# A change to a kernel

A Trainium2 kernel in raw Bass. Each change is traced through the code before it is run; then its result is given, and at the end why.

## The inputs

The reference program's inputs, by name, type and shape:

~~~text
L0_attn_a_x: float32 [8, 512, 128]
L0_attn_a_attn_circuit_params: float32 [16, 8]
L0_attn_a_ffn_circuit_params: float32 [16]
L0_attn_a_w1: float32 [512, 16]
L0_attn_a_b1: float32 [512]
L0_attn_a_w2: float32 [128, 512]
L0_attn_a_b2: float32 [128]
L0_attn_a_gamma1: float32 [128]
L0_attn_a_beta1: float32 [128]
L0_attn_a_gamma2: float32 [128]
L0_attn_a_beta2: float32 [128]
L0_attn_b_wq: float32 [128, 128]
L0_attn_b_wk: float32 [128, 128]
L0_attn_b_wv: float32 [128, 128]
L0_attn_b_wo: float32 [128, 128]
L0_attn_b_rf: float32 [32, 8]
L0_ffn_Wr: float32 [8, 128]
L0_ffn_W1: float32 [8, 128, 512]
L0_ffn_W2: float32 [8, 512, 128]
~~~

## The kernel

This version passes the check below. Parts that the changes do not touch are left out, as marked.

~~~python
import math
from contextlib import ExitStack
import concourse.bass as bass
from concourse import mybir
ALU = mybir.AluOpType
ACT = mybir.ActivationFunctionType
AX = mybir.AxisListType
F32 = mybir.dt.float32
BF16 = mybir.dt.bfloat16
I32 = mybir.dt.int32
P = 128
GT = 4
GN = GT * P
# ... lines 14 to 18 left out
def nth(i, q, k=0, K=1, base=0):
    return i * (2 * K) + (2 * k + q + 1 + base)
# ... lines 21 to 33 left out
class Steps:
    def __init__(self, eng, sem):
        self.eng, self.sem, self.base, self.n, self.i, self.per = eng, sem, 0, 0, 0, 0
    def loop(self, i, per, first=0):
        self.base += self.n - first * per
        self.i, self.per, self.n = i, per, 0
    def end(self, end):
        assert self.n == self.per, ("marks in this loop", self.n, self.per)
        self.base += self.per * end
        self.i, self.per, self.n = 0, 0, 0
# ... lines 44 to 47 left out
    def after(self, token):
        self.eng.wait_ge(self.sem, self.i * self.per + (self.base + token))
def build(nc, x_in, fw1, fb1, fw2, fb2, gamma1, beta1, gamma2, beta2, wq, wk, wv, wo, rf, wr, ew1, ew2, out):
    NTOK, C = x_in.shape
    NT = NTOK // P
    NG = NTOK // GN
    NI = NG // 2
    FF, NQ = fw1.shape
    FC = FF // P
    M, DH = rf.shape
    H = C // DH
# ... lines 59 to 61 left out
    SLOTS = 2
    NPOS = SLOTS * NTOK
    NB = NPOS // GN
    BPE = NB // NE
    NTS = SLOTS * NT
    NHI = NPOS // P
    HPC = P // M
    NJ = H // HPC
    assert C == P and FC == 4 and EC == 4 and NJ == 4 and BPE == 2 and NI == 4 and NTS == 64 and NQ == 16
    xf_dram = nc.dram_tensor("xf_dram", [NTOK, C], F32).ap()
    y_dram = nc.dram_tensor("y_dram", [NPOS, C], F32).ap()
    def rows(ap, first_tile, tiles=GT):
        return ap[bass.ds(first_tile * P, tiles * P), :].rearrange("(t p) c -> p t c", p=P)
    with ExitStack() as ctx:
# ... lines 76 to 79 left out
        def sem(name):
            return ctx.enter_context(nc.semaphore(name))
# ... lines 82 to 85 left out
        iota_lo = sb("iota_lo", [P, P], BF16)
        iota_i = sb("iota_i", [P, P], I32)
        pcol_i = sb("pcol_i", [P, 1], I32)
        pcol = sb("pcol", [P, 1])
# ... lines 90 to 93 left out
        gb = sb("gb", [P, 5, C])
# ... lines 95 to 98 left out
        w2t = sb("w2t", [P, FC, C])
        wr_nat = sb("wr_nat", [NE, C])
        wrt = sb("wrt", [C, NE])
        wqkv_t = sb("wqkv_t", [P, 3, C])
        wot = sb("wot", [P, C])
# ... lines 104 to 109 left out
        ew2_sb = [sb(f"ew2_{s}", [P, EC, C]) for s in range(2)]
        x_all = sb("x_all", [P, NT, C])
        logits = sb("logits", [P, NE, NT])
        def two(name, shape, dt=F32):
            return [sb(f"{name}{q}", shape, dt) for q in range(2)]
        pairs = [two(f"pair{n}_", [P, 2, GT, C]) for n in range(3)]
        def halves(n):
            return [[pairs[n][q][:, h, :, :] for q in range(2)] for h in range(2)]
        (xw, xb), (yt, rt), (x1, x1b) = halves(0), halves(1), halves(2)
# ... lines 119 to 122 left out
        ct = two("ct", [P, GT, C])
        sm = two("sm", [P, GT, C])
# ... lines 125 to 131 left out
        xn = two("xn", [P, GT, C])
        xf = two("xf", [P, GT, C])
# ... lines 134 to 137 left out
        y_idx = two("y_idx", [P, SLOTS, GT], I32)
        y_in = two("y_in", [P, SLOTS, GT, C])
        w_stage = two("w_stage", [P, SLOTS, GT])
        top = sb("top", [P, SLOTS, NT])
        eq = sb("eq", [P, NE, NT])
        order_key = sb("order_key", [P, NE, NT])
        key_max = sb("key_max", [P, NT])
        masked = sb("masked", [P, NE, NT])
        pick = sb("pick", [P, SLOTS, NE, NT])
        picked = sb("picked", [P, NE, NT], BF16)
        first_bonus = sb("first_bonus", [P, NE, NT])
        count_b = sb("count_b", [P, 2, P], BF16)
        posf = sb("posf", [P, NTS])
        posi = sb("posi", [P, 3, NTS], I32)
        hilo = sb("hilo", [P, 2, NTS])
        gate = sb("gate", [P, 3, NT])
        w_slot = sb("w_slot", [P, SLOTS, NT])
        at_pos = sb("at_pos", [P, 2, NHI])
        row_f = sb("row_f", [P, 2, NHI])
        scatter_all = sb("scatter_all", [P, NHI], I32)
        gather_all = sb("gather_all", [P, NHI], I32)
        kfeat = two("kfeat", [P, GT, 2, H * M])
# ... lines 160 to 165 stand in the diff
        sum0, xh, ax = ct[0], sm, ct[1]
        xt = xft
        sq = hid[0][:, 0:2, :].rearrange("p a (b c) -> p (a b) c", c=2 * C)
        v_sb = hid[0][:, 2, :].rearrange("p (t c) -> p t c", t=GT)
        kvt = [hid[0][:, 3, :].rearrange("p (a c) -> p a c", a=4), hid[1][:, 0, :].rearrange("p (a c) -> p a c", a=4)]
# ... lines 171 to 187 left out
        dve_steps = sem("dve_steps")
# ... lines 189 to 201 left out
        ffn_psum = sem("ffn_psum")
        xn_ready, x_kept = sem("xn_ready"), sem("x_kept")
        xf_ready = sem("xf_ready")
        xf_stored = [sem(f"xf_stored{q}") for q in range(2)]
        xf_free = [sem(f"xf_free{q}") for q in range(2)]
# ... lines 207 to 222 stand in the diff
            "attt_psum", "attt", "wo_psum", "xn", "xf", "xft_psum", "xft", "logit_psum", "logit_read", "kept_h", "kept_t", "wo_used")}
        b_xf_stored = [sem(f"att_xf_stored{q}") for q in range(2)]
        b_xf_free = [sem(f"att_xf_free{q}") for q in range(2)]
        eo_stored = [sem(f"eo_stored{s}") for s in range(2)]
        def run_pipeline(eng, work, steps=None, marks=0):
# ... lines 228 to 230 left out
            with eng.Fori(0, (NG - 4) // 2) as i:
                if steps:
                    steps.loop(i, marks)
                for off in (2, 3):
                    work(Batch(i, off), head=True, feat=True, tail=True, late=True)
            if steps:
                steps.end((NG - 4) // 2)
            work(Batch(0, NG - 2), head=True, feat=True, tail=True, late=True)
            work(Batch(0, NG - 1), head=False, feat=True, tail=True, late=True)
# ... lines 240 to 251 stand in the diff
            loads = [(w1_nat[:, :, 0:NQ], fw1.rearrange("(c p) k -> p c k", p=P)),
                     (w2_nat[:, :], fw2), (wr_nat[:, :], wr), (rf_nat[:, :], rf)]
            loads += [(gb[:, n, :], v.partition_broadcast(P)) for n, v in enumerate((gamma1, beta1, gamma2, beta2, fb2))]
            loads += [(w_nat[:, n, :], w) for n, w in enumerate((wq, wk, wv, wo))]
            for q in range(2):
                sp.dma_start(xw[q][:, :, :], rows(x_in, q * GT)).then_inc(x_loaded[q], 16)
            for dst, src in loads:
                sp.dma_start(dst, src).then_inc(weights_in, 16)
            with nc.allow_non_contiguous_dma("b1 lies along the partitions once"):
                sp.dma_start(w1_nat[:, :, NQ:NQ + 1], fb1.rearrange("(c p k) -> p c k", p=P, k=1)).then_inc(weights_in, 16)
            def load_expert(e, s):
                sp.dma_start(ew1_sb[s][:, :], ew1[bass.ds(e, 1), :, :].rearrange("a c f -> c (a f)")).then_inc(ew_loaded[s], 16)
                sp.dma_start(ew2_sb[s][:, :, :], ew2[bass.ds(e, 1), :, :].rearrange("a (k p) c -> p (a k) c", p=P))\
# ... lines 265 to 267 left out
            for q in range(2):
                sp.sem_inc(xf_free[q], 1)
            def store_xf(i, q, run):
                sp.wait_ge(xf_ready, nth(i, q, base=PREP[run]))
                sp.dma_start(rows(xf_dram, (i * 2 + q) * GT), xf[q][:, :, :]).then_inc(xf_stored[q], 16)
            def free_xf(i, q, run):
                sp.wait_ge(xf_stored[q], i * 16 + (16 + run * 16 * NI))
                sp.sem_inc(xf_free[q], 1)
            with sp.Fori(0, NI - 1) as i:
                for q in range(2):
                    sp.wait_ge(x_stats_used, nth(i, q))
                    sp.wait_ge(xb_ready, nth(i, q))
                    sp.dma_start(xw[q][:, :, :], rows(x_in, (i * 2 + q) * GT + 2 * GT)).then_inc(x_loaded[q], 16)
# ... lines 281 to 284 left out
            for q in range(2):
                store_xf(NI - 1, q, 0)
            for q in range(2):
                free_xf(NI - 1, q, 0)
            def experts(run):
                def store_sorted(i, s):
                    sp.wait_ge(eo_ready, nth(i, s))
                    sp.dma_start(rows(y_dram, i * (2 * GT) + s * GT), expert_out[s][:, :, :]).then_inc(eo_stored[s], 16)
                with sp.Fori(0, NE // 2 - 1) as i:
                    for e in range(2):
# ... lines 295 to 297 left out
                        sp.wait_ge(eo_psum, i * 4 + (2 * e + 2 + run * NB))
# ... lines 299 to 302 left out
                            store_sorted(i, s)
                if run == 0:
                    for s in range(2):
                        sp.wait_ge(eo_psum, NB - 2 + 2 * s)
                        load_expert(s, s)
# ... lines 308 to 317 stand in the diff
            with sp.Fori(0, NI) as i:
                for q in range(2):
                    b = Batch(i, q)
                    sp.wait_ge(S["xf"], b.n())
                    sp.dma_start(rows(xf_dram, b.tile()), xf[q][:, :, :]).then_inc(b_xf_stored[q], 16)
# ... lines 323 to 340 stand in the diff
            step = Steps(pool, pool_steps)
            m = [step.mark(g.memset(ident[:, :], 0.0)), step.mark(g.memset(after_tri[:, :], 1.0)),
                 step.mark(g.memset(kv_mask[:, :, :], 1.0)), step.mark(g.memset(head_mask[:, :], 1.0)),
                 step.mark(g.iota(iota_i[:, :], pattern=[[1, P]], base=0, channel_multiplier=0)),
                 step.mark(g.iota(pcol_i[:, :], pattern=[[0, 1]], base=0, channel_multiplier=1))]
# ... lines 346 to 348 left out
            for e in range(NE):
                g.memset(first_bonus[:, e, :], float(NE - e))
# ... lines 351 to 353 left out
            m.append(step.mark(last))
# ... lines 355 to 375 left out
            def tile_bcast(row):
                return gb[:, row, :].unsqueeze(1).broadcast_to([P, GT, C])
            pool.wait_ge(weights_in, 16 * 14)
            with pool.Fori(0, NI) as i:
                inverse_root(lambda q: nth(i, q, 0, A_LN))
                for q in range(2):
                    pool.wait_ge(x_loaded[q], i * 16 + 16)
                    g.tensor_tensor(xb[q][:, :, :], xw[q][:, :, :], tile_bcast(BE2), ALU.add).then_inc(xb_ready, 1)
                inverse_root(lambda q: nth(i, q, 1, A_LN))
                for q in range(2):
                    pool.wait_ge(x1_ready, nth(i, q))
                    g.tensor_tensor(x1b[q][:, :, :], x1[q][:, :, :], tile_bcast(B2), ALU.add).then_inc(x1b_ready, 1)
                inverse_root(lambda q: nth(i, q, 2, A_LN))
                inverse_root(lambda q: nth(i, q, 3, A_LN))
            def experts(run):
                def issue_gather(s):
                    pool.sem_inc(pool_held, 1)
                    for t in range(GT):
                        g.indirect_dma_start(gathered[s][:, t, :], None, xf_dram[:, :],
                                             bass.IndirectOffsetOnAxis(gather_idx[s][:, t:t + 1], 0))\
                            .then_inc(gathered_in[s], 16)
                def issue_scatter(s):
                    pool.sem_inc(pool_held, 1)
# ... lines 399 to 404 stand in the diff
                for s in range(2):
                    g_tok = step.mark(g.tensor_copy(gather_idx[s][:, :], gather_all[:, s * GT:(s + 1) * GT]))
                    step.after(g_tok)
                    issue_gather(s)
                def work(i, s, ahead):
                    if ahead:
                        pool.wait_ge(gt_psum, nth(i, s, base=run * NB))
                        pool.wait_ge(gathered_in[s], i * (16 * GT) + (16 * GT + run * 16 * GT * (NB // 2)))
                        pool.sem_inc(pool_held, 1)
                        tok = step.mark(g.tensor_copy(gather_idx[s][:, :], gather_all[:, bass.ds(i * (2 * GT) + (s + 2) * GT, GT)]))
# ... lines 415 to 418 left out
                    if ahead != "first":
                        pool.wait_ge(scattered[s], i * (16 * GT))
                    pool.sem_inc(pool_held, 1)
                    tok = step.mark(g.tensor_copy(scatter_idx[s][:, :], scatter_all[:, bass.ds(i * (2 * GT) + s * GT, GT)]))
                    step.after(tok)
                    pool.wait_ge(eo_ready, nth(i, s, base=run * NB))
                    issue_scatter(s)
                for s in range(2):
                    work(0, s, "first")
                with pool.Fori(1, NB // 2 - 1) as i:
                    step.loop(i, 2 + 2 * run, 1)
                    for s in range(2):
                        work(i, s, True)
                step.end(NB // 2 - 1)
# ... lines 433 to 435 left out
            position = posi[:, 0, :].rearrange("p (s t) -> p s t", s=SLOTS)
            def y_indices(b):
                pool.sem_inc(pool_held, 1)
                return step.mark(g.tensor_copy(y_idx[b.q][:, :, :], position[:, :, bass.ds(b.tile(), GT)]))
            def y_gather(b, s):
                for t in range(GT):
                    g.indirect_dma_start(y_in[b.q][:, s, t, :], None, y_dram[:, :],
                                         bass.IndirectOffsetOnAxis(y_idx[b.q][:, s, t:t + 1], 0)).then_inc(y_gathered[b.q], 16)
            def inverse_root_of(w, b):
# ... lines 445 to 448 left out
                g.tensor_tensor(shift_w[:, :], neg_w[:, :], rstd_w[:, :], ALU.mult).then_inc(S["rstd_" + w], 1)
# ... lines 450 to 452 left out
            for s in range(SLOTS):
                y_gather(Batch(0, 0), s)
            def attention_step(b, head, feat, tail, late):
                more = head and not (isinstance(b.i, int) and b.off == NG - 2)
# ... lines 457 to 468 left out
                if feat:
                    pool.wait_ge(S["scale"], b.n())
                    pool.sem_inc(pool_held, 1)
                    g.tensor_copy(vk[b.q][:, 1, :, :].rearrange("p t (h d) -> p t h d", h=H),
                                  scl[:, :, H:2 * H].unsqueeze(3).broadcast_to([P, GT, H, DH])).then_inc(S["krep"], 1)
# ... lines 474 to 478 left out
        def _(act):
            a = nc.scalar.activation
            act.wait_ge(consts_ready, 1)
            def transpose_out(i, q, ready, signal, value, psum, dst):
                act.wait_ge(ready, value)
                a(dst, psum, ACT.Copy).then_inc(signal, 1)
            def prepare(i, q, run):
                act.wait_ge(xft_psum, nth(i, q, base=PREP[run]))
                a(xft[q][:, :], TA[q][:, :], ACT.Copy).then_inc(xft_ready, 1)
            def keep(i, q, value):
                act.wait_ge(xn_ready, value)
                a(x_all[:, bass.ds(i * (2 * GT) + q * GT, GT), :], xn[q][:, :, :], ACT.Copy).then_inc(x_kept, 1)
            with act.Fori(0, NI) as i:
                for q in range(2):
                    act.wait_ge(angle_ready, nth(i, q))
                    a(ct[q][:, :, :], rt[q][:, :, :], ACT.Sin, bias=half_pi[:, 0:1], scale=-TWO_PI).then_inc(cos_ready, 1)
                for q in range(2):
                    act.wait_ge(qangle_ready, nth(i, q))
                    a(qc[q][:, :, :], q_ang[q][:, 1, :, :], ACT.Sin, bias=half_pi[:, 0:1], scale=-TWO_PI).then_inc(qcos_ready, 1)
                for q in range(2):
                    act.wait_ge(qt_psum, nth(i, q))
                    a(q_t[q][:, :], TA[q][:, :].bitcast(BF16)[:, 0:GN], ACT.Copy).then_inc(qt_ready, 1)
# ... lines 501 to 503 left out
                        a(hid[q][:, 2 * half:2 * half + 2, :], F[:, 2 * half:2 * half + 2, :], ACT.Relu).then_inc(h_ready, 1)
                for q in range(2):
                    keep(i, q, nth(i, q, base=XN[0]))
                for q in range(2):
                    prepare(i, q, 0)
# ... lines 509 to 514 stand in the diff
                        act.wait_ge(eh_psum, i * 4 + (2 * s + half + 1 + run * 2 * NB))
                        a(hid[s][:, 2 * half:2 * half + 2, :], F[:, 2 * half:2 * half + 2, :], ACT.Gelu).then_inc(eh_ready, 1)
                with act.Fori(0, NB // 2) as i:
                    for s in range(2):
                        work(i, s)
            route(0)
            experts(0)
            def out_of_psum(ready, value, dst, src, signal):
                act.wait_ge(S[ready], value)
                a(dst, src, ACT.Copy).then_inc(S[signal], 1)
            def normalise(w, b, dst, src, signal):
                rstd_w, shift_w = ln[w][4:]
                act.wait_ge(S["rstd_" + w], b.n())
                for t in range(GT):
                    ins = a(dst[:, t, :], src[:, t, :], ACT.Identity, bias=shift_w[:, t:t + 1], scale=rstd_w[:, t:t + 1])
                ins.then_inc(S[signal], 1)
            def attention_step(b, head, feat, tail, late):
                h, t_, l_ = b.plus(1), b.plus(-1), b.plus(-2)
                def unit(u):
                    kind, half, r = u // 2, u % 2, u % 2
                    if kind == 0:
                        dst = [kfeat[b.q][:, 2 * half:2 * half + 2, sc, :] for sc in range(2)]
                    else:
                        dst = [qfeat[b.q][:, sc, 2 * half:2 * half + 2, :] for sc in range(2)]
                    act.wait_ge(S["ang"], b.k(u, 4))
                    a(dst[0], ang[r].rearrange("p (a b) -> p a b", a=2), ACT.Sin, scale=TWO_PI).then_inc(S["sin"], 1)
                    act.wait_ge(S["abs"], b.k(u, 4))
                    a(dst[1], ang_abs[r].rearrange("p (a b) -> p a b", a=2), ACT.Sin, bias=half_pi[:, 0:1], scale=-TWO_PI)\
# ... lines 543 to 545 left out
                if late:
                    normalise("t", l_, xf[l_.q], xn[l_.q], "xf")
                if feat:
                    act.wait_ge(S["nrm"], b.n())
                    a(scl[:, :, :], nrm[:, :, :], ACT.Exp, scale=-0.5).then_inc(S["scale"], 1)
                if tail:
                    act.wait_ge(S["num_psum"], t_.n())
                    a(num_s, T_A[:, :].rearrange("p (t c) -> p t c", t=GT), ACT.Copy)
                    a(den_s, T_B[:, :].rearrange("p (t c) -> p t c", t=GT), ACT.Copy).then_inc(S["num"], 1)
# ... lines 555 to 560 left out
                if late:
                    a(x_all[:, bass.ds(l_.tile(), GT), :], xn[l_.q][:, :, :], ACT.Copy).then_inc(S["kept_t"], 1)
# ... lines 563 to 570 left out
                if head:
                    for t in range(GT):
# ... lines 573 to 576 left out
                        a(sq[:, t, :], bank[:, 0:2 * C], ACT.Square)
                        a(v_sb[:, t, :], bank[:, 2 * C:3 * C], ACT.Copy).then_inc(S["qkv_used"], 1)
                    a(x_all[:, bass.ds(h.tile(), GT), :], xh[h.q][:, :, :], ACT.Copy).then_inc(S["kept_h"], 1)
# ... lines 580 to 585 left out
        def _(dve):
# ... lines 587 to 591 left out
            v.tensor_copy(iota_lo[:, :], iota_i[:, :])
            v.tensor_copy(pcol[:, :], pcol_i[:, :])
            dve.wait_ge(weights_in, 16 * 14)
            v.tensor_copy(rf_rep[:, :, :], rf_nat[:, :].unsqueeze(1).broadcast_to([M, H, DH])).then_inc(setup_dve, 1)
# ... lines 596 to 598 left out
            rest_b = posf[:, 0:FC].unsqueeze(2)
            wn, bn = w1_nat[:, :, 0:NQ], w1_nat[:, :, NQ:NQ + 1]
            k6 = 6 * NQ
            def cols(part, n=NQ):
                return split[:, :, part * NQ:part * NQ + n]
# ... lines 604 to 623 left out
            v.tensor_copy(wqkv_t[:, :, :].rearrange("p a b -> p (a b)"), F[:, 2, 0:3 * C])
            v.tensor_copy(wot[:, :], F[:, 2, 3 * C:4 * C])
            v.tensor_copy(wrt[:, :], F[:, 3, 0:NE])
            v.scalar_tensor_tensor(rf_block[:, :, :], F[:, 3, P:P + M].unsqueeze(1).broadcast_to([P, H, M]), TURN,
                                   head_mask[:, :].unsqueeze(2).broadcast_to([P, H, M]), ALU.mult, ALU.mult)\
# ... lines 629 to 632 left out
            def magnitude(dst, src):
                return v.tensor_scalar(dst.bitcast(I32), src.bitcast(I32), 0x7FFFFFFF, None, ALU.bitwise_and)
            def ln_stats(src, scale):
                tok = [0, 0]
                for q in range(2):
                    for t in range(GT):
                        ins = v.bn_stats(stats[q][:, t, :], src(q)[:, t, :])
# ... lines 640 to 647 left out
                for q in range(2):
                    step.after(tok2[q])
                    v.tensor_scalar(var[q][:, :], mv[q][:, :, 1], EPS, scale, ALU.add, ALU.mult).then_inc(var_ready, 1)
            def normalise(dst, src, rstd_value):
                last = []
                for q in range(2):
                    dve.wait_ge(rstd_ready, rstd_value(q))
                    for t in range(GT):
                        ins = v.tensor_scalar(dst(q)[:, t, :], src(q)[:, t, :], mv[q][:, t, 0:1], rstd[q][:, t:t + 1],
# ... lines 657 to 659 left out
            def scale_shift(mid, dst, src, gamma_row, shift, rstd_value):
                toks, last = [], []
                for q in range(2):
                    for t in range(GT):
                        ins = v.scalar_tensor_tensor(mid[q][:, t, :], src[q][:, t, :], mv[q][:, t, 0:1], gb[:, gamma_row, :],
                                                     ALU.subtract, ALU.mult)
                    toks.append(MARK(ins))
                for q in range(2):
                    step.after(toks[q])
                    dve.wait_ge(rstd_ready, rstd_value(q))
                    for t in range(GT):
                        ins = v.scalar_tensor_tensor(dst[q][:, t, :], mid[q][:, t, :], rstd[q][:, t:t + 1], shift(q, t),
# ... lines 672 to 674 left out
            def prepare(i, run, rstd_value):
                ln_stats(lambda q: xn[q], 1.0)
                for q in range(2):
                    dve.wait_ge(xf_free[q], i + (1 + run * NI))
# ... lines 679 to 681 left out
                for q in range(2):
                    dve.wait_ge(logit_psum, nth(i, q, base=PREP[run]))
                    v.tensor_copy(logits[:, :, bass.ds(i * (2 * GT) + q * GT, GT)].rearrange("p e t -> p t e"),
                                  TB[q][:, 0:GT * NE].rearrange("p (t e) -> p t e", e=NE)).then_inc(logit_ready, 1)
            with dve.Fori(0, NI) as i:
                step.loop(i, A_STEPS)
                for q in range(2):
                    dve.wait_ge(x_loaded[q], i * 16 + 16)
                ln_stats(lambda q: xw[q], (2 * math.pi) ** 2)
                last = normalise(lambda q: yt[q], lambda q: xw[q], lambda q: nth(i, q, 0, A_LN))
# ... lines 692 to 694 left out
                for q in range(2):
                    dve.wait_ge(x_stats_used, nth(i, q))
                    tok[q] = MARK(v.tensor_scalar(rt[q][:, :, :], yt[q][:, :, :], ROUND, ROUND, ALU.add, ALU.subtract))
# ... lines 698 to 704 left out
                for q in range(2):
                    dve.wait_ge(cos_ready, nth(i, q))
                for d in range(1, DH):
                    for q in range(2):
                        if d > 1:
                            step.after(tok[q])
                        tok[q] = MARK(v.tensor_tensor(cv[q][:, :, d], cv[q][:, :, d], cv[q][:, :, d - 1], ALU.mult))
                for q in range(2):
                    step.after(tok[q])
                    tok[q] = MARK(v.scalar_tensor_tensor(sm[q][:, :, :], yt[q][:, :, :], 2 * math.pi, ct[q][:, :, :],
                                                         ALU.mult, ALU.add))
                for q in range(2):
                    step.after(tok[q])
                ln_stats(lambda q: sm[q], 1.0)
                last = scale_shift(yt, x1, sm, G1, lambda q, t: gb[:, BE1, :], lambda q: nth(i, q, 1, A_LN))
# ... lines 720 to 722 left out
                for q in range(2):
                    dve.wait_ge(x1_ready, nth(i, q))
                    tok[q] = MARK(v.tensor_scalar(qy[q], x1[q][:, :, 0:NQ], TURN, None, ALU.mult))
                for q in range(2):
                    step.after(tok[q])
                    tok[q] = MARK(v.tensor_scalar(q_ang[q][:, 0, :, :], qy[q], ROUND, ROUND, ALU.add, ALU.subtract))
# ... lines 729 to 734 left out
                for q in range(2):
                    dve.wait_ge(qcos_ready, nth(i, q))
                k = 1
                while k < NQ:
                    for q in range(2):
# ... lines 740 to 743 left out
                        tok[q] = MARK(v.tensor_tensor(b[:, :, 1, :], b[:, :, 1, :],
                                                      b[:, :, 0, k - 1:k].broadcast_to([P, nb, k]), ALU.mult))
                    k *= 2
                def part(q, first, n):
                    return q_split[q][:, :, first * NQ:(first + n) * NQ].rearrange("p t (n k) -> p t n k", n=n)
                def spread(src, n):
                    return src.unsqueeze(2).broadcast_to([P, GT, n, NQ])
                for q in range(2):
                    step.after(tok[q])
                    tok[q] = MARK(v.tensor_copy(part(q, 0, 3), spread(qc[q][:, :, :], 3)))
# ... lines 754 to 756 left out
                for q in range(2):
                    step.after(tok[q])
                    tok[q] = MARK(v.tensor_copy(part(q, 3, 2), spread(q_rest[q][:, 0, :, :], 2)))
# ... lines 760 to 766 left out
                for q in range(2):
                    dve.wait_ge(ffn_psum, nth(i, q))
                    dve.wait_ge(x1b_ready, nth(i, q))
                    tok[q] = MARK(v.tensor_tensor(sm[q][:, :, :].rearrange("p a b -> p (a b)"), TB[q][:, :],
                                                  x1b[q][:, :, :].rearrange("p a b -> p (a b)"), ALU.add))
                for q in range(2):
                    step.after(tok[q])
                ln_stats(lambda q: sm[q], 1.0)
                for q in range(2):
                    dve.wait_ge(xb_ready, nth(i, q))
                last = scale_shift(yt, xn, sm, G2, lambda q, t: xb[q][:, t, :], lambda q: nth(i, q, 2, A_LN))
                for q in range(2):
                    last[q].then_inc(xn_ready, 1)
                for q in range(2):
                    dve.wait_ge(xn_ready, nth(i, q, base=XN[0]))
                prepare(i, 0, lambda q: nth(i, q, 3, A_LN))
            step.end(NI)
            def route(run):
                def chain(ins):
                    step.after(MARK(ins))
                def over_e(ap):
                    return ap.rearrange("p e t -> p t e")
                def tb(ap):
                    return ap.unsqueeze(1).broadcast_to([P, NE, NT])
                if run == 0:
                    dve.wait_ge(logit_ready, nth(NI - 1, 1))
                else:
                    dve.wait_ge(S["logit_read"], NG)
                src = logits
                for s in range(SLOTS):
                    chain(v.tensor_reduce(top[:, s, :], over_e(src[:, :, :]), AX.X, ALU.max))
                    chain(v.tensor_tensor(eq[:, :, :], src[:, :, :], tb(top[:, s, :]), ALU.is_equal))
                    chain(v.tensor_tensor(order_key[:, :, :], eq[:, :, :], first_bonus[:, :, :], ALU.mult))
                    chain(v.tensor_reduce(key_max[:, :], over_e(order_key[:, :, :]), AX.X, ALU.max))
                    chain(v.tensor_tensor(pick[:, s, :, :], order_key[:, :, :], tb(key_max[:, :]), ALU.is_equal))
                    if s == 0:
                        chain(v.scalar_tensor_tensor(masked[:, :, :], pick[:, 0, :, :], -3.0e38, logits[:, :, :],
                                                     ALU.mult, ALU.add))
                        src = masked
                v.tensor_tensor(picked[:, :, :], pick[:, 0, :, :], pick[:, 1, :, :], ALU.add).then_inc(picked_ready, 1)
                v.tensor_tensor(gate[:, 0, :], top[:, 1, :], top[:, 0, :], ALU.subtract).then_inc(gap_ready, 1)
                dve.wait_ge(gap_exp, run + 1)
                chain(v.tensor_scalar(gate[:, 2, :], gate[:, 1, :], 1.0, None, ALU.add))
                chain(v.reciprocal(w_slot[:, 0, :], gate[:, 2, :]))
                MARK(v.tensor_tensor(w_slot[:, 1, :], gate[:, 1, :], w_slot[:, 0, :], ALU.mult))
                dve.wait_ge(count_psum, run + 1)
                for h in range(2):
                    ins = v.tensor_scalar(count_b[:, h, :], ones_row[:, :], TB[0][:, h:h + 1], None, ALU.mult)
                ins.then_inc(count_ready, 1)
                dve.wait_ge(pos_psum, run + 1)
                pos = TA[0][:, 0:NE * NT].rearrange("p (e t) -> p e t", e=NE)
                for s in range(SLOTS):
                    dst = (eq, order_key)[s]
                    chain(v.tensor_tensor(dst[:, :, :], pick[:, s, :, :], pos, ALU.mult))
                    chain(v.tensor_reduce(posf[:, s * NT:(s + 1) * NT], over_e(dst[:, :, :]), AX.X, ALU.add))
# ... lines 822 to 834 stand in the diff
                chain(v.tensor_scalar(row_f[:, 1, :], row_f[:, 0, :], float(NTOK), -float(NTOK), ALU.is_ge, ALU.mult))
                v.tensor_copy(scatter_all[:, :], row_f[:, 0, :])
                v.tensor_tensor(gather_all[:, :], row_f[:, 0, :], row_f[:, 1, :], ALU.add).then_inc(index_ready, 1)
            def experts(run):
                def take_rows(i, s):
                    dve.wait_ge(gt_psum, nth(i, s, base=run * NB))
                    v.tensor_copy(xft[s][:, :], TA[s][:, :]).then_inc(gt_ready, 1)
                def give_rows(i, s, first):
                    dve.wait_ge(eo_psum, nth(i, s, base=run * NB))
                    if not first:
# ... lines 845 to 851 left out
                with dve.Fori(1, NB // 2 - 1) as i:
                    take_rows(i, 1)
                    give_rows(i, 0, False)
                    take_rows(i + 1, 0)
                    give_rows(i, 1, False)
# ... lines 857 to 884 stand in the diff
                h, t_, l_ = b.plus(1), b.plus(-1), b.plus(-2)
                def stats_of(w, src):
                    st, mv_w = ln[w][0:2]
                    for t in range(GT):
                        ins = v.bn_stats(st[:, t, :], src[:, t, :])
# ... lines 890 to 897 left out
                def finish_stats(w, tok):
                    _, mv_w, var_w, neg_w = ln[w][0:4]
                    step.after(tok)
                    v.tensor_scalar(neg_w[:, :], mv_w[:, :, 0], -1.0, None, ALU.mult)
                    v.tensor_scalar(var_w[:, :], mv_w[:, :, 1], EPS, None, ALU.add).then_inc(S["var_" + w], 1)
# ... lines 903 to 905 left out
                def round_(u):
                    src, dst, r = unit_views(u)
# ... lines 908 to 910 left out
                    return MARK(v.tensor_scalar(dst, src, ROUND, ROUND, ALU.add, ALU.subtract))
                def less(u, tok):
                    src, dst, r = unit_views(u)
                    step.after(tok)
                    v.tensor_tensor(dst, src, dst, ALU.subtract).then_inc(S["ang"], 1)
# ... lines 916 to 919 left out
                def add_expert(s, tok):
                    if s == 0:
                        dve.wait_ge(y_gathered[h.q], h.turns(16 * SLOTS * GT))
                    step.after(tok)
                    for t in range(GT):
                        if s == 0:
                            dst, add = sum0[:, t:t + 1, :], x_all[:, bass.ds(h.tile() + t, 1), :]
                        else:
                            dst, add = xh[h.q][:, t:t + 1, :], sum0[:, t:t + 1, :]
                        ins = v.scalar_tensor_tensor(dst, y_in[h.q][:, s, t:t + 1, :], w_stage[h.q][:, s, t:t + 1], add,
                                                     ALU.mult, ALU.add)
                    return MARK(ins)
                if late:
                    dve.wait_ge(S["wo_psum"], l_.n())
                    dve.wait_ge(S["kept_h"], l_.n())
                    for t in range(GT):
                        ins = v.tensor_tensor(xn[l_.q][:, t:t + 1, :], x_all[:, bass.ds(l_.tile() + t, 1), :],
                                              T_B[:, t * P:(t + 1) * P].unsqueeze(1), ALU.add)
                    ins.then_inc(S["wo_used"], 1)
                if head:
                    w_tok = MARK(v.tensor_copy(w_stage[h.q][:, :, :], w_slot[:, :, bass.ds(h.tile(), GT)]))
                if feat:
                    tok = round_(0)
                if late:
                    dve.wait_ge(S["wo_used"], l_.n())
                    l_tok = stats_of("t", xn[l_.q])
# ... lines 946 to 954 left out
                if tail:
                    dve.wait_ge(S["kv_psum"], t_.n())
                    v.tensor_tensor(kvm[:, :, :, :].rearrange("p a j v -> p (a j) v"),
                                    T_B[:, :].rearrange("p (a v) -> p a v", v=HPC * DH),
                                    kv_mask[:, :, :].rearrange("p a b -> p (a b)").unsqueeze(1)
                                    .broadcast_to([P, 4 * NJ, HPC * DH]), ALU.mult).then_inc(S["kvm"], 1)
                if feat:
                    dve.wait_ge(S["qkv_used"], b.k(3, 4))
                    v.tensor_reduce(nrm[:, :, :], sq.rearrange("p t (h d) -> p t h d", d=DH), AX.X, ALU.add)\
# ... lines 964 to 971 left out
                if feat:
                    absolute(1)
                    dve.wait_ge(S["scale"], b.n())
                    v.tensor_tensor(vk[b.q][:, 0, :, :].rearrange("p t (h d) -> p t h d", h=H),
                                    v_sb.rearrange("p t (h d) -> p t h d", h=H),
                                    scl[:, :, H:2 * H].unsqueeze(3).broadcast_to([P, GT, H, DH]), ALU.mult)\
                        .then_inc(S["vk"], 1)
                if late:
                    dve.wait_ge(S["logit_psum"], l_.n())
                    v.tensor_copy(logits[:, :, bass.ds(l_.tile(), GT)].rearrange("p e t -> p t e"),
# ... lines 982 to 996 left out
                if tail:
                    dve.wait_ge(S["numt_psum"], t_.n())
                    zz = T_B[:, :].rearrange("p (t h d) -> p t h d", t=GT, h=H)[:, :, :, 0]
                    t_tok = MARK(v.tensor_tensor(zq[:, 0, :, :], zz, q_scale[t_.q][:, :, :], ALU.mult))
# ... lines 1001 to 1006 left out
                    if feat:
                        v.tensor_scalar(q_scale[b.q][:, :, :], scl[:, :, 0:H], 1.0 / M, None, ALU.mult)
                    step.after(t_tok)
                    t_tok = MARK(v.tensor_tensor(zq[:, 0, :, :], zq[:, 2, :, :], q_scale[t_.q][:, :, :], ALU.mult))
# ... lines 1011 to 1013 left out
                    v.tensor_tensor(att.rearrange("p t (h d) -> p t h d", h=H),
                                    T_A[:, :].rearrange("p (t h d) -> p t h d", t=GT, h=H),
                                    zq[:, 0, :, :].unsqueeze(3).broadcast_to([P, GT, H, DH]), ALU.mult)\
                        .then_inc(S["att"], 1)
                elif feat:
                    less(3, tok)
                    v.tensor_scalar(q_scale[b.q][:, :, :], scl[:, :, 0:H], 1.0 / M, None, ALU.mult)
                    absolute(3)
# ... lines 1022 to 1034 stand in the diff
            tr = nc.tensor.transpose
            pe.wait_ge(weights_in, 16 * 14)
            pe.wait_ge(consts_ready, 1)
            pe.wait_ge(setup_dve, 2)
            pe.wait_ge(w_split_ready, 1)
# ... lines 1040 to 1051 left out
            def four_transposes(dst, src, signal):
                for t in range(GT):
                    ins = tr(dst[:, t * P:(t + 1) * P], src(t), ident[:, :])
                ins.then_inc(signal, 1)
            def prepare(i, run):
                for q in range(2):
                    pe.wait_ge(xf_ready, nth(i, q, base=PREP[run]))
                    four_transposes(TA[q], lambda t: xf[q][:, t, :], xft_psum)
                for q in range(2):
                    pe.wait_ge(xft_ready, nth(i, q, base=PREP[run]))
# ... lines 1062 to 1064 left out
            with pe.Fori(0, NI) as i:
                for q in range(2):
                    pe.wait_ge(qsplit_ready, nth(i, q))
# ... lines 1068 to 1070 left out
                for q in range(2):
                    pe.wait_ge(qt_ready, nth(i, q))
# ... lines 1073 to 1087 left out
            def route(run):
# ... lines 1089 to 1091 left out
                    ins = mm(TB[0][:, h:h + 1], chosen[:, h * P:(h + 1) * P], ones_row[:, 0:1], start=True, stop=True)
                ins.then_inc(count_psum, 1)
                pe.wait_ge(count_ready, run + 1)
                n = NE * NT
                mm(TA[0][:, 0:n], after_tri[:, P:2 * P], chosen, start=True, stop=False)
# ... lines 1097 to 1103 stand in the diff
            def experts(run):
                gathers = run * 16 * GT * (NB // 2)
                pe.wait_ge(index_ready, run + 1)
                def turn(i, s):
                    pe.wait_ge(gathered_in[s], i * (16 * GT) + (16 * GT + gathers))
                    four_transposes(TA[s], lambda t: gathered[s][:, t, :], gt_psum)
                def up(i, s, e):
                    pe.wait_ge(gt_ready, nth(i, s, base=run * NB))
# ... lines 1112 to 1133 left out
                with pe.Fori(0, NE // 2) as k:
# ... lines 1135 to 1139 left out
            def attention_step(b, head, feat, tail, late):
# ... lines 1141 to 1163 left out
                if tail:
                    pe.wait_ge(S["kvm"], t_.n())
                    pe.wait_ge(S["feat"], t_.k(3, 4))
                    for a, dst in ((0, T_A), (1, T_B)):
                        for sc in range(2):
                            for j in range(NJ):
                                ins = mm(dst[j * VW:(j + 1) * VW, :], kvm[:, 2 * a + sc, j, :], qfeat[t_.q][:, sc, j, :],
# ... lines 1171 to 1184 left out
                if feat:
                    pe.wait_ge(S["feat"], b.k(1, 4))
                    pe.wait_ge(S["qkv_used"], b.k(3, 4))
                    for a in range(2):
                        pe.wait_ge(S[("vk", "krep")[a]], b.n())
                        for t in range(GT):
                            for j in range(NJ):
                                ins = mm(H_A[j * VW:(j + 1) * VW, a * 2 * P:(a + 1) * 2 * P].rearrange("p (s c) -> p s c", s=2),
                                         vk[b.q][:, a, t, j * VW:(j + 1) * VW], kfeat[b.q][:, t, :, j * P:(j + 1) * P],
# ... lines 1194 to 1200 left out
                def qkv(t):
                    if t >= 2:
                        pe.wait_ge(S["qkv_used"], h.k(t - 2, 4))
                    mm((H_A, H_B)[t % 2][:, 0:3 * C], xt[h.q][:, t * P:(t + 1) * P], wqkv, start=True, stop=True)\
# ... lines 1205 to 1232 left out
def kernel(**inputs):
# ... lines 1234 to 1238 left out
    for name in _INS:
# ... lines 1240 to 1244 left out
        args.append(nc.dram_tensor(f"in_{name}", a.shape, mybir.dt.from_np(a.dtype), kind="ExternalInput").ap())
    rows_out = (shape[0] * shape[1], shape[2])
    args.append(nc.dram_tensor("out_dram", rows_out, F32, kind="ExternalOutput").ap())
# ... lines 1248 to 1250 left out
~~~

## The check

Each version is built for the chip and then run in the instruction-level simulator with its race detector on. The run must end, and the outputs must be finite and agree with the reference within bounds. A version can fail by a data race, a semaphore race, a deadlock, NaN or inf, wrong values, a read of memory that it has not written, or a refusal by the build. The simulator fills memory that was never written with NaN and refuses most reads of bytes that still belong to an earlier tile.

## Change 1, to the kernel above

~~~diff
--- before.py
+++ after.py
@@ -160,6 +160,9 @@
         qfeat = two("qfeat", [P, 2, NJ, GN])
         lo_hot = kfeat[0][:].rearrange("p a b c -> p (a b c)").bitcast(BF16).rearrange("p (s c) -> p s c", c=P)
         hi_hot = qfeat[0][:].rearrange("p a b c -> p (a b c)").bitcast(BF16).rearrange("p (s k c) -> p s k c", k=2, c=NHI)
+        hi_one = kfeat[1][:].rearrange("p a b c -> p (a b c)").bitcast(BF16)[:, 0:NTS * NHI].rearrange("p (s c) -> p s c", c=NHI)
+        y_all = [kfeat[q][:].rearrange("p t s (i c) -> p (t s i c)", c=C)
+                 .rearrange("p (s i t c) -> p s i t c", s=SLOTS, t=GT, c=C) for q in range(2)]
         ang = [pairs[1][q][:, :, :, :].rearrange("p a b c -> p (a b c)") for q in range(2)]
         ang_abs = [pairs[2][q][:, :, :, :].rearrange("p a b c -> p (a b c)") for q in range(2)]
         vk = pairs[0]
@@ -207,16 +210,18 @@
         xft_psum, xft_ready, logit_psum, logit_ready = sem("xft_psum"), sem("xft_ready"), sem("logit_psum"), sem("logit_ready")
         gap_ready, gap_exp = sem("gap_ready"), sem("gap_exp")
         picked_ready, count_psum, count_ready, pos_psum = sem("picked_ready"), sem("count_psum"), sem("count_ready"), sem("pos_psum")
-        hot_ready, inv_psum, index_ready = sem("hot_ready"), sem("inv_psum"), sem("index_ready")
+        hilo_ready, lo_ready, hi_one_ready, hi_row_ready, hi_col_ready = (
+            sem(n) for n in ("hilo_ready", "lo_ready", "hi_one_ready", "hi_row_ready", "hi_col_ready"))
+        inv_psum, index_ready = sem("inv_psum"), sem("index_ready")
         ew_loaded = [sem(f"ew_loaded{s}") for s in range(2)]
         gathered_in = [sem(f"gathered_in{s}") for s in range(2)]
         gt_psum, gt_ready, eh_psum, eh_ready, eo_psum, eo_ready = (
             sem("gt_psum"), sem("gt_ready"), sem("eh_psum"), sem("eh_ready"), sem("eo_psum"), sem("eo_ready"))
         scattered = [sem(f"scattered{s}") for s in range(2)]
-        y_loaded = [sem(f"y_loaded{q}") for q in range(2)]
+        y_loaded = [sem(f"y_loaded{b}") for b in range(NG)]
         y_gathered = [sem(f"y_gathered{q}") for q in range(2)]
         out_ready = sem("out_ready")
-        out_stored = [sem(f"out_stored{q}") for q in range(2)]
+        out_stored = sem("out_stored")
         S = {name: sem("att_" + name) for name in (
             "var_h", "rstd_h", "var_t", "rstd_t", "ax", "axt_psum", "axt", "qkv_psum", "qkv_used", "nrm", "scale", "vk", "krep",
             "proj_psum", "ang", "abs", "sin", "feat", "kvt_psum", "kvt", "kv_psum", "kvm", "num_psum", "num", "numt_psum", "att",
@@ -240,12 +245,16 @@
             work(Batch(0, NG), head=False, feat=False, tail=True, late=True)
             work(Batch(0, NG + 1), head=False, feat=False, tail=False, late=True)
         ATT_POOL, ATT_DVE = 6, 30
-        A_STEPS, B_STEPS, C_STEPS = 64, 32, 6
+        A_STEPS = 64
         A_LN, B_LN = 4, 2
         LN_A0 = 0
         LN_B0 = LN_A0 + A_LN * NG
         PREP = (0, NG)
         XN = (0, 2 * NG)
+        HS = 4
+        CPS = NTS // HS
+        def hot_part(n):
+            return slice(n * CPS, (n + 1) * CPS)
         block = ctx.enter_context(nc.Block())
         @block.sync
         def _(sp):
@@ -308,10 +317,6 @@
                 if run == 1:
                     for s in range(2):
                         sp.wait_ge(scattered[s], 16 * GT * (NB // 2))
-            def load_y(i, q):
-                first = (i * 2 + q) * GT
-                for s in range(SLOTS):
-                    sp.dma_start(y_in[q][:, s, :, :], rows(y_dram, first + s * NT)).then_inc(y_loaded[q], 16)
             experts(0)
             for q in range(2):
                 sp.sem_inc(b_xf_free[q], 1)
@@ -323,18 +328,15 @@
                     sp.wait_ge(b_xf_stored[q], b.turns(16))
                     sp.sem_inc(b_xf_free[q], 1)
             experts(1)
-            for q in range(2):
-                load_y(0, q)
-            with sp.Fori(0, NI - 1) as i:
+            for b in range(NG):
+                for s in range(SLOTS):
+                    sp.dma_start(y_all[b % 2][:, s, b // 2, :, :], rows(y_dram, b * GT + s * NT)).then_inc(y_loaded[b], 16)
+            with sp.Fori(0, NI) as i:
                 for q in range(2):
                     sp.wait_ge(out_ready, nth(i, q))
-                    sp.dma_start(rows(out, (i * 2 + q) * GT), xn[q][:, :, :]).then_inc(out_stored[q], 16)
-                    load_y(i + 1, q)
-            for q in range(2):
-                sp.wait_ge(out_ready, nth(NI - 1, q))
-                sp.dma_start(rows(out, (2 * NI - 2 + q) * GT), xn[q][:, :, :]).then_inc(out_stored[q], 16)
-            for q in range(2):
-                sp.wait_ge(out_stored[q], 16 * NI)
+                    sp.dma_start(rows(out, (i * 2 + q) * GT), x_all[:, bass.ds(i * (2 * GT) + q * GT, GT), :])\
+                        .then_inc(out_stored, 16)
+            sp.wait_ge(out_stored, 16 * NG)
         @block.gpsimd
         def _(pool):
             g = nc.gpsimd
@@ -399,6 +401,10 @@
                     for t in range(GT):
                         g.indirect_dma_start(y_dram[:, :], bass.IndirectOffsetOnAxis(scatter_idx[s][:, t:t + 1], 0),
                                              expert_out[s][:, t, :], None).then_inc(scattered[s], 16)
+                for n in range(HS):
+                    pool.wait_ge(hi_one_ready, run * HS + n + 1)
+                    g.tensor_tensor(hi_hot[:, hot_part(n), 1, :], hi_one[:, hot_part(n), :],
+                                    iota_lo[:, hot_part(n)].unsqueeze(2).broadcast_to([P, CPS, NHI]), ALU.mult).then_inc(hi_col_ready, 1)
                 pool.wait_ge(index_ready, run + 1)
                 for q in range(2):
                     pool.wait_ge((xf_stored, b_xf_stored)[run][q], 16 * NI)
@@ -509,6 +515,9 @@
             def route(run):
                 act.wait_ge(gap_ready, run + 1)
                 a(gate[:, 1, :], gate[:, 0, :], ACT.Exp).then_inc(gap_exp, 1)
+                for n in range(HS):
+                    act.wait_ge(hi_one_ready, run * HS + n + 1)
+                    a(hi_hot[:, hot_part(n), 0, :], hi_one[:, hot_part(n), :], ACT.Copy, scale=pcol[:, 0:1]).then_inc(hi_row_ready, 1)
             def experts(run):
                 def work(i, s):
                     for half in range(2):
@@ -822,13 +831,14 @@
                 chain(v.tensor_copy(posi[:, 0, :], posf[:, :]))
                 MARK(v.tensor_scalar(posi[:, 1, :], posi[:, 0, :], 7, None, ALU.logical_shift_right))
                 chain(v.tensor_scalar(posi[:, 2, :], posi[:, 0, :], P - 1, None, ALU.bitwise_and))
-                chain(v.tensor_copy(hilo[:, :, :], posi[:, 1:3, :]))
+                v.tensor_copy(hilo[:, :, :], posi[:, 1:3, :]).then_inc(hilo_ready, 1)
+                dve.wait_ge(hilo_ready, run + 1)
+                for n in range(HS):
+                    v.tensor_tensor(hi_one[:, hot_part(n), :], iota_lo[:, 0:NHI].unsqueeze(1).broadcast_to([P, CPS, NHI]),
+                                    hilo[:, 0, hot_part(n)].unsqueeze(2).broadcast_to([P, CPS, NHI]), ALU.is_equal)\
+                        .then_inc(hi_one_ready, 1)
                 for s in range(NTS):
-                    v.tensor_scalar(lo_hot[:, s, :], iota_lo[:, :], hilo[:, 1, s:s + 1], None, ALU.is_equal)
-                    v.tensor_scalar(hi_hot[:, s, 0, :], iota_lo[:, 0:NHI], hilo[:, 0, s:s + 1], pcol[:, 0:1],
-                                    ALU.is_equal, ALU.mult)
-                    v.tensor_scalar(hi_hot[:, s, 1, :], iota_lo[:, 0:NHI], hilo[:, 0, s:s + 1], float(s),
-                                    ALU.is_equal, ALU.mult).then_inc(hot_ready, 1)
+                    v.tensor_scalar(lo_hot[:, s, :], iota_lo[:, :], hilo[:, 1, s:s + 1], None, ALU.is_equal).then_inc(lo_ready, 1)
                 dve.wait_ge(inv_psum, run + 1)
                 chain(v.tensor_copy(at_pos[:, :, :].rearrange("p k c -> p (k c)"), TB[1][:, 0:2 * NHI]))
                 chain(v.scalar_tensor_tensor(row_f[:, 0, :], at_pos[:, 1, :], float(P), at_pos[:, 0, :], ALU.mult, ALU.add))
@@ -857,28 +867,25 @@
                 take_rows(NB // 2 - 1, 1)
                 give_rows(NB // 2 - 1, 0, False)
                 give_rows(NB // 2 - 1, 1, False)
-            def combine(i, run, finish):
-                tok = [0, 0]
-                for q in range(2):
-                    tok[q] = MARK(v.tensor_copy(w_stage[q][:, :, :], w_slot[:, :, bass.ds(i * (2 * GT) + q * GT, GT)]))
-                    MARK(v.tensor_copy(xw[q][:, :, :], x_all[:, bass.ds(i * (2 * GT) + q * GT, GT), :]))
-                for q in range(2):
-                    tok[q] = step.n
-                step.after(tok[1])
+            def combine(i):
+                toks = []
                 for s in range(SLOTS):
                     for q in range(2):
                         if s == 0:
-                            dve.wait_ge(y_loaded[q], i * 32 + 32)
+                            dve.wait_ge(y_loaded[2 * i + q], 16 * SLOTS)
+                            if i:
+                                dve.wait_ge(out_ready, nth(i - 1, q))
                         else:
-                            step.after(tok[q])
-                        dst, add = (sm, xw) if s == 0 else (xn, sm)
+                            step.after(toks[q])
                         for t in range(GT):
-                            ins = v.scalar_tensor_tensor(dst[q][:, t, :], y_in[q][:, s, t, :], w_stage[q][:, s, t:t + 1],
-                                                         add[q][:, t, :], ALU.mult, ALU.add)
+                            tile = (2 * i + q) * GT + t
+                            src, dst = ((x_all[:, tile, :], sm[q][:, t, :]), (sm[q][:, t, :], x_all[:, tile, :]))[s]
+                            ins = v.scalar_tensor_tensor(dst, y_all[q][:, s, i, t, :], w_slot[:, s, tile:tile + 1], src,
+                                                         ALU.mult, ALU.add)
                         if s == 0:
-                            tok[q] = MARK(ins)
+                            toks.append(MARK(ins))
                         else:
-                            ins.then_inc(finish, 1)
+                            ins.then_inc(out_ready, 1)
             route(0)
             experts(0)
             def attention_step(b, head, feat, tail, late):
@@ -1022,13 +1029,8 @@
             run_pipeline(dve, attention_step, step, ATT_DVE)
             route(1)
             experts(1)
-            combine(0, 1, out_ready)
-            with dve.Fori(1, NI) as i:
-                step.loop(i, C_STEPS, 1)
-                for q in range(2):
-                    dve.wait_ge(out_stored[q], i * 16)
-                combine(i, 1, out_ready)
-            step.end(NI)
+            for i in range(NI):
+                combine(i)
         @block.tensor
         def _(pe):
             mm = nc.tensor.matmul
@@ -1097,7 +1099,10 @@
                 mm(TA[0][:, 0:n], count_b[:, 0, :], after_tri[:, P:3 * P], start=False, stop=False)
                 mm(TA[0][:, 0:n], count_b[:, 1, :], after_tri[:, 0:2 * P], start=False, stop=True).then_inc(pos_psum, 1)
                 for s in range(NTS):
-                    pe.wait_ge(hot_ready, run * NTS + s + 1)
+                    pe.wait_ge(lo_ready, run * NTS + s + 1)
+                    if s % CPS == 0:
+                        pe.wait_ge(hi_row_ready, run * HS + s // CPS + 1)
+                        pe.wait_ge(hi_col_ready, run * HS + s // CPS + 1)
                     ins = mm(TB[1][:, 0:2 * NHI], lo_hot[:, s, :], hi_hot[:, s, :, :].rearrange("p k c -> p (k c)"),
                              start=(s == 0), stop=(s == NTS - 1))
                 ins.then_inc(inv_psum, 1)
~~~

### Trace

1. Hunks in order.
- Views: `hi_one` (bf16) in `kfeat[1]`; `y_all[q]` (fp32) over `kfeat[q]`.
- Semaphores: `hot_ready` replaced by five; eight `y_loaded`; one `out_stored`.
- Constants: `B_STEPS`, `C_STEPS` dropped; `HS`, `CPS`, `hot_part` added.
- SP: `load_y` removed.
- SP tail: 16 loads into `y_all`, 8 stores from `x_all`.
- Pool `experts`: four products into `hi_hot[:, :, 1, :]`.
- ACT `route`: four scaled copies into `hi_hot[:, :, 0, :]`.
- DVE `route`: writes `hi_one` and `lo_hot`.
- DVE `combine`: rewritten around `y_all`, `sm`, `x_all`.
- DVE tail: four unrolled calls, `out_stored` waits gone.
- PE `route`: new waits before the matmuls into `TB[1]`.

2. Shapes. `NI == 4` gives NG 8, NTOK 4096, NT 32, NPOS 8192, NHI 64, NB 16, CPS 16. `NJ = H // HPC = 4` gives H·M = 512, so `kfeat[q]` holds 4·2·512 = 4096 fp32 per partition. `hi_one` takes 4096 of 8192 bf16 elements. `y_all` splits 4096 as s 2, i 4, t 4, c 128, and `b // 2` runs 0..3. Both views fit, and no allocation is added.

3. Names and counts. Semaphores grow by 4 + 6 − 1 = 9, against the 256 on the core, of which some are reserved (the Trainium skill, "Trainium Kernel Development and Optimization", gives the 256); the full total cannot be formed. `C_STEPS` was used in the removed `step.loop`. No printed line uses `B_STEPS`, and the printed DVE expert loop has no `step.loop`. A use in an omitted line cannot be seen.

4. Values of `hi_hot`. Old: plane 0 = (column == hi[s])·p, plane 1 = (column == hi[s])·s. New: `hi_one[p, s, c]` = (`iota_lo[c]` == `hilo[p, 0, s]`). ACT scales by `pcol`, which is p. Pool multiplies by `iota_lo[:, hot_part(n)]`; with `channel_multiplier=0` column s holds s, so part 0 gives 0..15 and part 3 gives 48..63. Integers up to 127 are exact in bf16, so both planes equal the old ones.

5. Operands. All three Pool operands are in SBUF, so the PSUM ban is not touched. The ACT scale is an fp32 `[P, 1]` operand, a form that `normalise` uses with Identity; for Copy the Trainium skill does not say that a pointer scale is refused. The DVE inputs all start at partition 0. The final stores take a register-held offset on the SBUF side along the free dimension only, tiles 0..3 at i=0, q=0 and 28..31 at i=3, q=1, inside NT = 32.

6. Does anyone read `hilo`, `hi_one`, `pcol` or `iota_lo` early? The `hilo` copy increments `hilo_ready`, and `dve.wait_ge(hilo_ready, run + 1)` precedes every reader. ACT and Pool wait `hi_one_ready` at 1..4 in run 0 and 5..8 in run 1, one increment per part from DVE alone. The four parts cover s 0..63, so all of `hi_one` is written under that name. `iota_lo` and `pcol` are DVE's early writes, with many semaphore-waited DVE steps between them and the first `hi_one_ready`.

7. PE waits. Run 0: s=0 needs `lo_ready` 1, row 1, col 1; s=16 needs 17, 2, 2; s=48 needs 49, 4, 4; s=63 needs 64. Run 1: s=0 needs 65, 5, 5; s=63 needs 128, with 8 and 8 met at s=48. The totals 128, 8, 8 match the producers, given the calls of ACT `route(1)` and Pool `experts(1)` in omitted lines; DVE's existing waits on `gap_exp` 2 and SP's on `scattered` already demand those calls. ACT and Pool write interleaved but disjoint 128-byte runs.

8. A cycle? ACT increments `gap_exp` before it waits `hi_one_ready`, and DVE consumes `gap_exp` before `hi_one`. Pool waits `hi_one_ready` before `index_ready`, and DVE's route up to `hi_one` needs only `logit_ready` or `logit_read`, `gap_exp`, `count_psum`, `pos_psum`. `inv_psum` follows the row and column signals, which depend on nothing later. The chain is acyclic.

9. Reuse of `kfeat[1]` and `qfeat[0]`.
- After run 0, attention overwrites them. The readers of `hi_one` signal row/col, PE waits, then `inv_psum`, `index_ready`, the expert matmuls and `eh_psum`, which ACT waits on before its Sin writes.
- Before run 1, PE reads `kfeat[1]` for batch 7 and `qfeat[0]` for batch 6. The Trainium skill, "TensorE: Matmul & The Clock Gate", states that matmuls complete in program order, so the last `logit_psum` covers those reads. `dve.wait_ge(S["logit_read"], NG)` follows it, and ACT and Pool sit behind `hi_one_ready` 5.
- Whether an omitted line aliases `kfeat[1]` is not visible.

10. Loads into `y_all`. Could they overwrite `lo_hot` or `hi_one` while in use? SP first passes `sp.wait_ge(scattered[s], 16 * GT * (NB // 2))` = 512. The scatters follow `index_ready` 2, which follows `inv_psum` 2, the end of all readers. The same wait completes the writes of `y_dram`. Source tiles are b·4 + s·32: b=0 reads 0 and 32, b=7 reads 28 and 60, as `load_y` did. Each (s, b) has its own destination slice.

11. DMA semaphores. `y_loaded[b]` gets two DMAs and is waited at 32. `out_stored` gets eight and is waited only at 128. The Trainium skill, "DMA: Bandwidth & Descriptors", warns that partial counts on a shared semaphore prove nothing; both waits are the full sum, so the warning is met.

12. `combine` by hand. i=0: s=0 reads `x_all` tiles 0..7 and writes `sm[q]`, with marks `toks[0]`, `toks[1]`; s=1 waits each mark, reads `sm[q]`, writes the same `x_all` tiles, `out_ready` 1 then 2. i=1: q=0 waits `y_loaded[2]` and `out_ready` ≥ 1, q=1 waits `y_loaded[3]` and ≥ 2, so `sm[q]` is rewritten only after its readers. i=3: waits 5 and 6, produces 7 and 8. SP waits 2i+q+1, the matching values. Result: x + w0·y0 + w1·y1, with `w_slot[:, s, tile]` the column formerly staged.

13. Removed waits and marks. The `out_stored[q]` wait protected the reused `xn[q]`; each `x_all` tile is now written once and stored once. `y_in` reuse is gone. `Steps` outside a loop has i = per = 0 and counts in `n`, so the dropped `chain` and the eight new marks shift increments and waits together; `loop` folds `n` into `base`, and A_STEPS and ATT_DVE bodies are untouched. `w_slot[:, 1, :]` is marked and later `chain` waits exceed that mark. ACT's last `x_all` write (`kept_t`) precedes its `gap_exp` 2, which DVE waits on.

14. Weighing. No printed line yields a race, an ambiguous wait, a cycle or a changed value. What remains rests on unseen matter: a builder rule on the register-offset SBUF source or the Copy scale, or an omitted alias. The riskiest new access is the DMA fill of `y_all` over `lo_hot` and `hi_one`, closed by `sp.wait_ge(scattered[s], 16 * GT * (NB // 2))`. The version is expected to pass.

Verdict before the run: it passes the check (chance of passing: 76 in 100).

### Result

The version passed the check.

## Why change 1 passed

A near version failed with a data race:

~~~text
RaceCondition: Single-core race (core 0)
WRITE(sm0) without proper synchronization with prior op READ(sm0) which is DVE instruction #1416, but this WRITE is only synchronized with DVE instructions through #1415.
Prior Instruction I-3583 : DVE TensorScalarPtr wait:S[dve_steps]>=436 out=[dt.float32@x_all_set:[[4096, 128], [1, 128]]] in=[dt.float32@kfeat0_set+2048:[[4096, 128], [1, 128]], dt.float32@w_slot_set+32:[[64, 128], [1, 1]], dt.float32@sm0_set:[[512, 128], [1, 128]]] op0=AluOpType.mult reverse0=False op1=AluOpType.add reverse1=False apply_transpose=False is_tensor_scalar_addr=False is_scalar_tensor_tensor=True is_tensor_tensor_scan=False negate_second_output=False 
[cut]
~~~

From that version to this one (the hunks that bear on the fault; 7 others are left out):

~~~diff
--- before.py
+++ after.py
@@ -868,4 +874,6 @@
                         if s == 0:
                             dve.wait_ge(y_loaded[2 * i + q], 16 * SLOTS)
+                            if i:
+                                dve.wait_ge(out_ready, nth(i - 1, q))
                         else:
                             step.after(toks[q])
~~~

The weak place was the reuse of `sm[q]` in the unrolled `combine`. Each trip writes `sm[q]` at s=0 and reads it at s=1, all on DVE. In the first kernel, `dve.wait_ge(out_stored[q], i * 16)` opened each later trip and stood behind `out_ready`, so it also ordered this reuse. The change removes it. The line that now holds is `dve.wait_ge(out_ready, nth(i - 1, q))`. Trip 1 waits for 1 and 2, and trip 3 for 5 and 6. These increments sit on the last s=1 reader of each `sm[q]`.

The near version lacks that line. The prior read I-3583 has `kfeat0_set+2048` (s stride 4·4·128), `w_slot_set+32` (s=1, tile 0) and `x_all` at offset 0, so it is trip 0, s=1, q=0, t=0. The message is cut before the writer, which is likely trip 1, s=0, q=0, t=0. `step.after(toks[1])` covers DVE instructions only up to the last s=0 instruction of trip 0, which fits "through #1415" against reader #1416.

The rule comes from the message: a write after a read on the same engine, here DVE, needs a wait or an explicit drain that covers the reader. The Trainium skill, "VectorE: DVE Perf Modes", measures stale data for a same-engine read after write and does not say for write after read. Whether the near version would harm a chip is not run.

The trace in hindsight. Step 12 decided it: it ran the `out_ready` waits (1, 2 for trip 1; 5, 6 for trip 3) against the readers of `sm[q]`. Step 13 credited the removed `out_stored[q]` wait with `xn[q]` and missed that it also ordered `sm[q]`. Step 14 ranked the `y_all` fill riskiest, while the near version broke at `sm0`.

Steps 3, 7 and 9 rested on left-out lines. Step 10 did too, since 512 presumes scatters in run 1 alone. The pass settles, for build and simulator, the Copy with a pointer scale, the register-offset store from `x_all`, the dropped `B_STEPS`, and any alias of `kfeat[1]`.

To carry over. When a per-trip wait is removed or a loop is unrolled in raw Bass, list every scratch tile that the next trip rewrites, not just the one the wait was written for. Check that a wait or an explicit drain that covers its last reader precedes the rewrite, also when reader and writer share an engine.
